# A change to a kernel

A Trainium2 kernel in raw Bass. Each change is traced through the code before it is run; then its result is given, and at the end why.

## The inputs

From the reference program:

~~~python
kernel_name = 'mk_gnn_ffn_d1_gnn_r32_80f084'
~~~

The reference program's inputs, by name, type and shape:

~~~text
x: float32 [3125, 256]
src: int32 [53125]
dst: int32 [53125]
edge_attr_16: float32 [53125, 16]
L0_gnn_ee_w1: float32 [5, 16, 256]
L0_gnn_ee_b1: float32 [5, 256]
L0_gnn_ee_w2: float32 [5, 256, 256]
L0_gnn_ee_b2: float32 [5, 256]
L0_gnn_eps: float32 [5]
L0_gnn_mlp_w1: float32 [5, 256, 512]
L0_gnn_mlp_b1: float32 [5, 512]
L0_gnn_bn1_g: float32 [5, 512]
L0_gnn_bn1_b: float32 [5, 512]
L0_gnn_mlp_w2: float32 [5, 512, 256]
L0_gnn_mlp_b2: float32 [5, 256]
L0_gnn_bn_g: float32 [5, 256]
L0_gnn_bn_b: float32 [5, 256]
L0_ffn_sW1: float32 [256, 256]
L0_ffn_sb1: float32 [256]
L0_ffn_sW2: float32 [256, 128]
L0_ffn_sb2: float32 [128]
L0_ffn_sW3: float32 [128, 256]
L0_ffn_sb3: float32 [256]
L0_ffn_eW1: float32 [4, 256, 128]
L0_ffn_eb1: float32 [4, 128]
L0_ffn_eW2: float32 [4, 128, 64]
L0_ffn_eb2: float32 [4, 64]
L0_ffn_eW3: float32 [4, 64, 256]
L0_ffn_eb3: float32 [4, 256]
L0_ffn_gW: float32 [256, 4]
L0_ffn_gb: float32 [4]
~~~

## The kernel

This version passes the check below. Parts that the changes do not touch are left out, as marked.

~~~python
import concourse.bass as bass
from concourse import mybir
from contextlib import ExitStack
F32 = mybir.dt.float32
F32R = mybir.dt.float32r
I32 = mybir.dt.int32
ALU = mybir.AluOpType
ACT = mybir.ActivationFunctionType
AX = mybir.AxisListType.X
ds = bass.ds
N, D, DE, L, E = 3125, 256, 16, 5, 53125
D2 = 2 * D
TP = 125
NT = N // TP
# ... lines 15 to 39 stand in the diff
    def __init__(self, eng, sem, base=0):
        self.eng, self.sem, self.base, self.n = eng, sem, base, 0
    def __call__(self, ins):
        self.n += 1
        ins.then_inc(self.sem, 1)
        self.eng.wait_ge(self.sem, self.base + self.n)
def gnn_moe_kernel(nc, x, src, dst, edge_attr, ee_w1, ee_b1, ee_w2, ee_b2, eps, mlp_w1, mlp_b1,
                   bn1_g, bn1_b, mlp_w2, mlp_b2, bn_g, bn_b, sW1, sb1, sW2, sb2, sW3, sb3,
                   eW1, eb1, eW2, eb2, eW3, eb3, gW, gb, out):
    ctx = ExitStack()
    with ctx:
        def sb(name, shape, dt=F32):
# ... lines 52 to 59 stand in the diff
        u = sb("u", [128, 4, N])
        u_flat = u[:, :, :].rearrange("p f n -> p (f n)")
        agg_flat = agg[:, :, :].rearrange("p t d -> p (t d)")
# ... lines 63 to 72 stand in the diff
        ones = sb("ones", [128, 128])
        part_id = sb("part_id", [128, 1])
        w1_high = sb("w1_high", [128, 1])
# ... lines 76 to 106 stand in the diff
        w1_l = sb("w1_l", [KA, D], F32R)
        w1_s = sb("w1_s", [KA, D], F32R)
        w2_raw = sb("w2_raw", [128, 2, D])
        w2_h = sb("w2_h", [128, 2, D], F32R)
# ... lines 111 to 114 left out
        at = sb("at", [KA, UN, GS], F32R)
        meta = sb("meta", [128, UN, 2, 2], I32)
        meta_f = meta[:, :, :, :].bitcast(F32)
        hid_h = sb("hid_h", [128, 2, 2, GS], F32R)
        hid_l = sb("hid_l", [128, 2, 2, GS], F32R)
        e_sb = sb("e_sb", [128, 4, 2, D])
# ... lines 121 to 143 left out
        lg = sb("lg", [128, NT, NE])
        pr = sb("pr", [128, NT, NE])
        rk = sb("rk", [128, NE, NT])
        cmp = sb("cmp", [128, NT])
# ... lines 148 to 163 stand in the diff
        h_rows, tab_made, tab_out = sem("h_rows"), sem("tab_made"), sem("tab_out")
        w_in, w_high, w_ready = sem("w_in"), sem("w_high"), sem("w_ready")
        m_in = sem("m_in")
        at_in = [sem(f"at_in{b}") for b in range(UN)]
        meta_in = [sem(f"meta_in{b}") for b in range(UN)]
        gathered = [sem(f"gathered{b}") for b in range(4)]
        mm1, mm2, mm3 = sem("mm1"), sem("mm2"), sem("mm3")
        hid_high, hid_low, e_out = sem("hid_high"), sem("hid_low"), sem("e_out")
        msg_high, msg_low, picked, added = sem("msg_high"), sem("msg_low"), sem("picked"), sem("added")
        z_tr, z_ev0, z_ev1 = sem("z_tr"), sem("z_ev0"), sem("z_ev1")
        u_mm, u_ev, bn1_ready = sem("u_mm"), sem("u_ev"), sem("bn1_ready")
        v_made, z2_mm, z2_ev, bn2_ready = sem("v_made"), sem("z2_mm"), sem("z2_ev"), sem("bn2_ready")
        zn_made, zn_tr = sem("zn_made"), sem("zn_tr")
        xr_in, y_made, y_tr, y_ev0, y_ev1 = sem("xr_in"), sem("y_made"), sem("y_tr"), sem("y_ev0"), sem("y_ev1")
        lg_mm, lg_ev, ex_ask, ex_done, w_made = (sem("lg_mm"), sem("lg_ev"), sem("ex_ask"),
                                                 sem("ex_done"), sem("w_made"))
        a_mm, a_ev, d_mm, d_ev = sem("a_mm"), sem("a_ev"), sem("d_mm"), sem("d_ev")
        out_made, out_done = sem("out_made"), sem("out_done")
# ... lines 182 to 194 left out
        def layer_norm(link, dve, a, o, asked, made):
            for t in range(NT):
                nc.vector.bn_stats(st_ln[0:TP, t, :], a[0:TP, t, :]).then_inc(link.sem, 1)
            link.n += NT
            dve.wait_ge(link.sem, link.base + link.n)
            for t in range(NT):
                nc.vector.bn_aggr(mv[0:TP, t, :], st_ln[0:TP, t, :]).then_inc(link.sem, 1)
            link.n += NT
            dve.wait_ge(link.sem, link.base + link.n)
            y = rsqrt(link, dve, mv[0:TP, :, 1], TP, NT, asked)
            for t in range(NT):
# ... lines 206 to 218 stand in the diff
                        sp.dma_start(vec_all[:, l, col:col + k],
                                     a[l, :].rearrange("(f p) -> p f", p=128)).then_inc(vec_in, 16)
                sp.dma_start(vec_all[:, :, V_EPS], eps.unsqueeze(0).to_broadcast([128, L])).then_inc(vec_in, 16)
                moe = [(sW1_s[:, :, :], sW1.rearrange("(k p) f -> p k f", p=128)),
# ... lines 223 to 225 left out
                       (gb_s[:, :], gb.unsqueeze(0).to_broadcast([128, NE])),
# ... lines 227 to 229 left out
                       (b_out[0:1, :], sb3.unsqueeze(0)),
                       (b_out[1:1 + NE, :], eb3)]
                for e in range(NE):
                    half = slice((e % 2) * EH2, (e % 2 + 1) * EH2)
                    moe += [(eW1_s[:, e, :, :], eW1[e, :, :].rearrange("(k p) f -> p k f", p=128)),
# ... lines 235 to 275 stand in the diff
                                 base=0, pattern=[[-1, 128]], channel_multiplier=1).then_inc(consts, 1)
                gp.affine_select(out=lower[:, :], in_=lower[:, :], compare_op=ALU.is_gt, fill=0.0,
                                 base=0, pattern=[[1, 128]], channel_multiplier=-1).then_inc(consts, 1)
                gp.affine_select(out=sel[:, :, :].rearrange("p q (r c) -> p q r c", r=2),
                                 in_=sel[:, :, :].rearrange("p q (r c) -> p q r c", r=2),
                                 compare_op=ALU.not_equal, fill=1.0, base=1,
                                 pattern=[[2, 2], [1, 2], [0, EH2]], channel_multiplier=-1).then_inc(consts, 1)
                gp.iota(iota_n[:, :], pattern=[[1, TP]], base=0, channel_multiplier=0,
                        allow_small_or_imprecise_dtypes=True).then_inc(consts, 1)
                gp.iota(part_id[:, :], pattern=[[0, 1]], base=0, channel_multiplier=1,
# ... lines 286 to 432 stand in the diff
            with eng.Fori(1, NIT - 1) as i:
                for b in range(UN):
                    step(i * UN + b, i, b)
            for b in range(UN):
                step((NIT - 1) * UN + b, NIT - 1, b)
        def is_past(g, k):
            return not isinstance(g, int) or g >= k
        def has(g, k):
            return not isinstance(g, int) or g + k < NG
        LAG, LAG_A = 4, 5
        GATHER_LAG = 3
        with nc.Block() as block:
            @block.sync
            def _(sp):
                with sp.Fori(0, L) as l:
                    sp.wait_ge(h_rows, (l + 1) * NT)
                    for k in range(4):
                        sp.dma_start(w1_raw[k * DE:(k + 1) * DE, :],
                                     ee_w1[ds(l, 1), :, :].rearrange("a k d -> (a k) d")).then_inc(w_in, 16)
                    for k in range(2):
                        sp.dma_start(w1_raw[4 * DE + k:4 * DE + k + 1, :], ee_b1[ds(l, 1), :]).then_inc(w_in, 16)
# ... lines 454 to 472 stand in the diff
                    for k in range(4):
                        sp.dma_start(m2[:, k, :], mlp_w2[ds(l, 1), k * 128:(k + 1) * 128, :]
# ... lines 475 to 482 stand in the diff
                    pool.wait_ge(tab_out, (l + 1) * 16)
                    pool.sem_inc(pool_pace)
                    def gather(g, i, b):
                        pool.wait_ge(meta_in[b], (l * NIT + i + 1) * 16)
                        pool.wait_ge(e_out, l * NG + g + 1)
                        pool.sem_inc(pool_pace)
                        for j in range(2):
                            nc.gpsimd.indirect_dma_start(
                                e_sb[:, b % 4, j, :], None, table,
                                bass.IndirectOffsetOnAxis(ap=meta[:, b, j, SRC:SRC + 1], axis=0),
                                compute_op=ALU.add).then_inc(gathered[b % 4], 16)
                    with pool.Fori(0, NIT) as i:
                        for b in range(UN):
                            gather(i * UN + b, i, b)
# ... lines 497 to 504 left out
            def _(act):
                with act.Fori(0, L) as l:
                    act.wait_ge(w_in, (l + 1) * 16 * 8)
                    nc.scalar.copy(w1_h[:, :], w1_raw[:, :]).then_inc(w_high, 1)
                    nc.scalar.copy(w2_h[:, :, :], w2_raw[:, :, :]).then_inc(w_high, 1)
# ... lines 510 to 512 left out
                    def hidden_high(g, b):
                        act.wait_ge(mm1, l * NG + g + 1)
# ... lines 515 to 518 left out
                    def evacuate(g, i, b):
                        act.wait_ge(mm2, l * NG + g + 1)
                        if is_past(g, 4):
                            act.wait_ge(msg_low, l * NG + g - 3)
                        nc.scalar.copy(e_sb[:, b % 4, :, :].rearrange("p a c -> p (a c)"), ps[:, 2 + b % 2, :])\
                            .then_inc(e_out, 1)
# ... lines 525 to 582 left out
            def _(dve):
                vc = nc.vector
                with dve.Fori(0, L) as l:
# ... lines 586 to 596 left out
                    link(vc.scalar_tensor_tensor(out=w1_s[:, :], in0=w1_l[:, :].bitcast(F32), scalar=w1_low[0:KA, :],
                                                 in1=w1_raw[:, :], op0=ALU.mult, op1=ALU.add))
                    vc.tensor_tensor(w2_l[:, :, :], w2_raw[:, :, :], w2_h[:, :, :].bitcast(F32),
                                     ALU.subtract).then_inc(w_ready, 1)
                    def hidden_low(g, b):
                        dve.wait_ge(hid_high, l * NG + g + 1)
                        vc.scalar_tensor_tensor(
                            out=hid_l[:, b, :, :].rearrange("p a c -> p (a c)"), in0=ps[:, b, :], scalar=0.0,
                            in1=hid_h[:, b, :, :].rearrange("p a c -> p (a c)").bitcast(F32), op0=ALU.max,
                            op1=ALU.subtract).then_inc(hid_low, 1)
                    def message_low(g, turn, b):
                        dve.wait_ge(meta_in[b], turn * 16)
                        if is_past(g, 2):
# ... lines 610 to 616 stand in the diff
                            out=msg_l[:, b % 2, :, :].rearrange("p a c -> p (a c)"),
                            in0=e_sb[:, b % 4, :, :].rearrange("p a c -> p (a c)"), scalar=0.0,
                            in1=msg_h[:, b % 2, :, :].rearrange("p a c -> p (a c)").bitcast(F32), op0=ALU.max,
                            op1=ALU.subtract).then_inc(msg_low, 1)
                    def add_sums(g, b):
                        t = dve.value_load(group_tile[0:1, ds(g, 1)], min_val=0, max_val=NT - 1)
                        dve.wait_ge(mm3, l * NG + g + 1)
                        if is_past(g, 1):
                            dve.wait_ge(added, l * NG + g)
                        dst_tile = agg[0:TP, ds(t, 1), :].rearrange("p a d -> p (a d)")
                        vc.tensor_tensor(dst_tile, dst_tile, ps[0:TP, 4 + b % 2, 0:D], ALU.add).then_inc(added, 1)
# ... lines 628 to 643 left out
                    for c, (t0, nt) in enumerate(CH):
# ... lines 645 to 648 left out
                        vc.tensor_copy(zT[:, c % 2, 1, 0:n], ps[:, 7, 0:n]).then_inc(z_ev1, 1)
                        for f in range(4):
                            dve.wait_ge(u_ev, l * NCH * 4 + c * 4 + f + 1)
                            last = vc.bn_stats(st1[:, f, c, :], u[:, f, t0 * TP:t0 * TP + n])
                    link(last)
                    dve.sem_inc(dve_pace)
                    for f in range(4):
                        last = vc.bn_aggr(mv[:, f, :], st1[:, f, :, :].rearrange("p c s -> p (c s)"))
                    link(last)
                    bn_affine(link, dve, 4, V_G1, V_BB1, l * 2 + 2, bn1_ready)
                    for c, (t0, nt) in enumerate(CH):
                        for f in range(2):
                            dve.wait_ge(z2_ev, l * NCH * 2 + c * 2 + f + 1)
                            last = vc.bn_stats(st2[:, f, c, :], z2[:, f, t0 * TP:(t0 + nt) * TP])
                    link(last)
                    dve.sem_inc(dve_pace)
                    for f in range(2):
                        last = vc.bn_aggr(mv[:, f, :], st2[:, f, :, :].rearrange("p c s -> p (c s)"))
                    link(last)
                    bn_affine(link, dve, 2, V_G2, V_BB2, l * 2 + 3, bn2_ready)
                    for t in range(NT):
                        dve.wait_ge(zn_tr, l * NT + t + 1)
                        last = vc.scalar_tensor_tensor(out=h[0:TP, t, :], in0=ps[0:TP, t % 4, 0:D],
# ... lines 672 to 677 left out
            def _(pe):
                with pe.Fori(0, L) as l:
                    pe.wait_ge(w_ready, l + 1)
                    def hidden(g, turn, b):
# ... lines 682 to 684 left out
                        for half in range(2):
                            last = nc.tensor.matmul(ps[:, b % 2, half * GS:(half + 1) * GS],
# ... lines 687 to 689 left out
                    def edge_out(g, b):
# ... lines 691 to 694 left out
                        for j in range(2):
                            terms = [(a, w, k) for k in range(2)
                                     for a, w in ((hid_h, w2_h), (hid_h, w2_l), (hid_l, w2_h))]
                            for n, (a, w, k) in enumerate(terms):
                                last = nc.tensor.matmul(ps[:, 2 + s, j * D:(j + 1) * D],
# ... lines 700 to 702 left out
                    def sums(g, b):
# ... lines 704 to 708 left out
                        for n, (j, m) in enumerate(((0, msg_h), (0, msg_l), (1, msg_h), (1, msg_l))):
                            last = nc.tensor.matmul(ps[0:TP, 4 + s, 0:D], pick[:, s, j, 0:TP], m[:, s, j, :],
# ... lines 711 to 724 left out
                    for c, (t0, nt) in enumerate(CH):
# ... lines 726 to 729 left out
                        for half in range(2):
                            for t in range(nt):
                                last = nc.tensor.transpose(ps[:, 6 + half, t * TP:(t + 1) * TP],
# ... lines 733 to 737 left out
                        for f in range(4):
                            if c >= 1:
                                pe.wait_ge(u_ev, l * NCH * 4 + (c - 1) * 4 + f + 1)
                            for k in range(2):
                                last = nc.tensor.matmul(ps[:, f, 0:n], m1[:, k, f * 128:(f + 1) * 128],
                                                        zT[:, c % 2, k, 0:n], start=(k == 0), stop=(k == 1))
                            last.then_inc(u_mm, 1)
                    for c, (t0, nt) in enumerate(CH):
# ... lines 746 to 749 left out
                        for f in range(2):
                            for k in range(4):
                                last = nc.tensor.matmul(ps[:, (c % 2) * 2 + f, 0:n], m2[:, k, f * 128:(f + 1) * 128],
                                                        v[:, c % 2, k, 0:n], start=(k == 0), stop=(k == 3))
                            last.then_inc(z2_mm, 1)
                    for c, (t0, nt) in enumerate(CH):
                        pe.wait_ge(zn_made, l * NCH * 2 + c * 2 + 2)
                        for t in range(t0, t0 + nt):
                            if t >= 4:
                                pe.wait_ge(h_rows, (l + 1) * NT + t - 3)
                            for f in range(2):
                                last = nc.tensor.transpose(ps[0:TP, t % 4, f * 128:(f + 1) * 128],
# ... lines 762 to 965 left out
~~~

## The check

Each version is built for the chip and then run in the instruction-level simulator with its race detector on. The run must end, and the outputs must be finite and agree with the reference within bounds. A version can fail by a data race, a semaphore race, a deadlock, NaN or inf, wrong values, a read of memory that it has not written, or a refusal by the build. The simulator fills memory that was never written with NaN and refuses most reads of bytes that still belong to an earlier tile. The race detector takes semaphore waits and drains, with what follows from them, as order. Queue order serves between TensorE's matmuls and transposes, except in the row-tile case below; on another engine it does not order a compute instruction's write after an earlier compute instruction's read, whatever the distance. It also counts as data races, when nothing orders them, two engines on one PSUM bank and 32-partition quadrant, reads included; two matmuls from different row tiles of one tiling mode into one bank and quadrant; and two Pool instructions in which different Q7 cores both read or both write the same 16 partitions, the cores being counted from each operand's start partition. A wait on an engine's compute instruction covers its earlier compute instructions. Most reads of SBUF or PSUM bytes last written under another tensor's name are refused, padding included.

## Change 1, to the kernel above

~~~diff
--- before.py
+++ after.py
@@ -15,25 +15,27 @@
 EC = E // TP
 GS = 256
 NG = (E + NT * (GS - 1)) // GS
-SLOTS = NG * GS
 UN = 8
 NIT = NG // UN
 assert NG % UN == 0 and N == NT * TP and E == EC * TP
 RW = 2 + DE
-SRC, DLOC, ATT = 0, 1, 2
+SRC, DST, ATT = 0, 1, 2
 EPS = 1e-5
 BIG = 3.0e38
 CH = [(t, min(4, NT - t)) for t in range(0, NT, 4)]
 NCH = len(CH)
 SB = 17
 NSB = EC // SB
-assert EC == SB * NSB
-FILL = 58
-NFILL = SLOTS // (128 * FILL)
-assert SLOTS == NFILL * 128 * FILL
-PK = 4
-NPK = NG // PK
-assert NG == PK * NPK and NPK % 2 == 0
+assert EC == SB * NSB and NSB % 2 == 1
+TAIL = GS
+Q = 4
+BLK = 128 * Q
+NBLK = -(-(E + TAIL) // (2 * BLK)) * 2
+EP = NBLK * BLK
+ATT_B = [(b, min(8, NBLK - b)) for b in range(0, NBLK, 8)]
+FULL = E // BLK
+FULL_P, REST = (E - FULL * BLK) // Q, E % Q
+assert REST > 0
 V_B1, V_G1, V_BB1, V_B2, V_G2, V_BB2, V_EPS, V_FLOOR, NV = 0, 4, 8, 12, 14, 16, 18, 19, 20
 NE, EH1, EH2, SH1, SH2 = 4, 128, 64, 256, 128
 class Link:
@@ -52,8 +54,9 @@
             return ctx.enter_context(nc.sbuf_tensor(name, shape, dt))
         def sem(name):
             return ctx.enter_context(nc.semaphore(name))
-        rec = nc.dram_tensor("slot_records", [SLOTS, RW], F32, kind="Internal").ap()
-        attr_t = nc.dram_tensor("attributes_t", [4 * DE, SLOTS], F32, kind="Internal").ap()
+        rec = nc.dram_tensor("edge_records", [E, RW], F32, kind="Internal").ap()
+        ends_d = nc.dram_tensor("edge_ends", [E + TAIL, 2], F32, kind="Internal").ap()
+        attr_t = nc.dram_tensor("attributes_t", [4 * DE, EP], F32, kind="Internal").ap()
         table = nc.dram_tensor("node_table", [N, D], F32, kind="Internal").ap()
         h = sb("h", [128, NT, D])
         agg = sb("agg", [128, NT, D])
@@ -63,10 +66,11 @@
         z2 = agg_flat[:, 0:2 * N].rearrange("p (f n) -> p f n", f=2)
         node_tab = u_flat[:, 0:NT * D].rearrange("p (t d) -> p t d", d=D)
         yT = u_flat[:, 0:2 * N].rearrange("p (f n) -> p f n", f=2)
-        attr_raw = u_flat[0:TP, 0:EC * DE].rearrange("p (c w) -> p c w", w=DE)
-        scratch = [u_flat[0:TP, EC * DE + k * EC:EC * DE + (k + 1) * EC] for k in range(11)]
-        dst_f, bucket, mask, prefix, rank, part, ones_c, dloc = scratch[:8]
-        src_i, dst_i, slot_i = (s.bitcast(I32) for s in scratch[8:])
+        ATT_W = NBLK * Q * DE
+        att_all = u_flat[:, 0:ATT_W].rearrange("p (b q w) -> p b q w", q=Q, w=DE)
+        scratch = [u_flat[0:TP, ATT_W + k * EC:ATT_W + (k + 1) * EC] for k in range(10)]
+        dst_f, bucket, mask, prefix, rank, part, ones_c = scratch[:7]
+        src_i, dst_i, place_i = (a.bitcast(I32) for a in scratch[7:])
         ident = sb("ident", [128, 128])
         iota_n = sb("iota_n", [128, TP])
         lower = sb("lower", [128, 128])
@@ -76,31 +80,39 @@
         w1_low = sb("w1_low", [128, 1])
         vec_all = sb("vec_all", [128, L, NV])
         vec = sb("vec", [128, NV])
-        counts = sb("counts", [128, NT])
-        cnt_i = sb("cnt_i", [128, NT], I32)
-        groups = sb("groups", [128, NT])
-        groups_end = sb("groups_end", [128, NT])
+        upto = sb("upto", [128, NT])
+        tile_part = sb("tile_part", [128, NT])
+        dst_next = sb("dst_next", [128, 1], I32)
+        dst_next_f = sb("dst_next_f", [128, 1])
+        breaks = sb("breaks", [128, 2])
+        unsorted = sb("unsorted", [1, 1], I32)
+        cnt = sb("cnt", [NT, 1])
+        cnt_i = sb("cnt_i", [NT, 1], I32)
+        groups = sb("groups", [NT, 1])
+        groups_end = sb("groups_end", [NT, 1])
+        slack = sb("slack", [NT, 1])
+        slack_b = sb("slack_b", [NT, 128])
+        ended = sb("ended", [NT, NG])
         offset = sb("offset", [128, NT])
-        gt_f = sb("gt_f", [1, NG])
-        g_iota = sb("g_iota", [1, NG])
+        g_iota = sb("g_iota", [128, NG])
+        first_f = sb("first_f", [1, NG])
+        first_edge = sb("first_edge", [1, NG], I32)
+        tile_base = sb("tile_base", [128, NG])
         group_tile = sb("group_tile", [1, NG], I32)
         def carve(*shape):
-            start = carve.at
-            size = 1
+            start, size = carve.at, 1
             for k in shape:
                 size *= k
             carve.at = start + size
             assert carve.at <= NT * D
-            letters = "abcd"[:len(shape)]
+            letters = "abcde"[:len(shape)]
             return agg_flat[:, start:carve.at].rearrange(
                 f"p ({' '.join(letters)}) -> p {' '.join(letters)}", **dict(zip(letters, shape)))
         carve.at = 0
-        clear = carve(FILL, RW)
         stage = carve(2, SB, RW)
         stage_ix = carve(2, SB).bitcast(I32)
-        att_in = carve(2, 2 * PK, RW)
-        att_hl = carve(2, 2 * PK, 2 * DE)
-        att_t = carve(2, PK * GS)[0:2 * DE, :, :]
+        ends = carve(EC, 2)
+        att_hl = carve(2, 4 * Q, 8 * DE)
         KA = 4 * DE + 2
         w1_raw = sb("w1_raw", [KA, D])
         w1_h = sb("w1_h", [KA, D], F32R)
@@ -148,16 +160,22 @@
         w5 = sb("w5", [128, NT, 1 + NE])
         sel = sb("sel", [1 + NE, 2, 128])
         wT = sb("wT", [1 + NE, 2, 500])
+        att_t = [e_sb[:, :, :, :].rearrange("p a b c -> p (a b c)"),
+                 v[:, :, :, :].rearrange("p a b c -> p (a b c)")]
+        pad = v[0:1, :, :, :].rearrange("p a b c -> p (a b c)")[:, 2048:2048 + 2 * TAIL]            .rearrange("p (n w) -> p n w", w=2)
         ps = ctx.enter_context(nc.psum_tensor("ps", [128, 8, 512], F32))
         edges_in, x_in, vec_in, moe_in = sem("edges_in"), sem("x_in"), sem("vec_in"), sem("moe_in")
         consts, pool_own = sem("consts"), sem("pool_own")
-        zeros_made, filled = sem("zeros_made"), sem("filled")
-        counts_made, sums_made, slots_made = sem("counts_made"), sem("sums_made"), sem("slots_made")
+        zeros_made, parts_made, parts_summed = sem("zeros_made"), sem("parts_made"), sem("parts_summed")
+        flag_made, groups_made, groups_summed = sem("flag_made"), sem("groups_made"), sem("groups_summed")
+        ended_made, ended_summed = sem("ended_made"), sem("ended_summed")
+        ends_made, ends_out, places_made = sem("ends_made"), sem("ends_out"), sem("places_made")
         pool_pace, dve_pace = sem("pool_pace"), sem("dve_pace")
-        staged = sem("staged")
+        staged, d_rank = sem("staged"), sem("d_rank")
+        staged_att = [sem(f"staged_att{b}") for b in range(2)]
         scattered = [sem(f"scattered{b}") for b in range(2)]
         d_pre, d_lay, d_moe = sem("d_pre"), sem("d_lay"), sem("d_moe")
-        att_loaded = [sem(f"att_loaded{b}") for b in range(2)]
+        att_loaded = [sem(f"att_loaded{k}") for k in range(len(ATT_B))]
         att_high, att_low, att_tr, att_ev = sem("att_high"), sem("att_low"), sem("att_tr"), sem("att_ev")
         att_out = [sem(f"att_out{b}") for b in range(2)]
         sqrt_ask, sqrt_done = sem("sqrt_ask"), sem("sqrt_done")
@@ -206,13 +224,59 @@
                 nc.vector.tensor_scalar(o[0:TP, t, :], a[0:TP, t, :], mv[0:TP, t, 0:1], y[0:TP, t:t + 1],
                                         ALU.subtract, ALU.mult).then_inc(made, 1)
         ctx.enter_context(nc.allow_non_contiguous_dma(reason="small vectors and slot records"))
+        def is_unsorted(eng):
+            eng.wait_ge(flag_made, 1)
+            return eng.value_load(unsorted[0:1, 0:1], min_val=0, max_val=E) > 0
+        def load_attributes(sp, a):
+            for k, (b0, nb) in enumerate(ATT_B):
+                for b in range(b0, min(b0 + nb, FULL)):
+                    sp.dma_start(att_all[:, b, :, :], a[b * BLK:(b + 1) * BLK, :]
+                                 .rearrange("(p q) w -> p q w", q=Q)).then_inc(att_loaded[k], 16)
+                if b0 <= FULL < b0 + nb:
+                    sp.dma_start(att_all[0:FULL_P, FULL, :, :], a[FULL * BLK:FULL * BLK + FULL_P * Q, :]
+                                 .rearrange("(p q) w -> p q w", q=Q)).then_inc(att_loaded[k], 16)
+                    sp.dma_start(att_all[FULL_P:FULL_P + 1, FULL, 0:REST, :], a[E - REST:E, :].unsqueeze(0))\
+                        .then_inc(att_loaded[k], 16)
+        def loads_of(k):
+            b0, nb = ATT_B[k]
+            return max(min(b0 + nb, FULL) - b0, 0) + (2 if b0 <= FULL < b0 + nb else 0)
+        def raw_of(k, half):
+            b0, nb = ATT_B[k]
+            b0, nb = b0 + half * nb // 2, nb // 2
+            return att_all[:, b0:b0 + nb, :, :].rearrange("p b q w -> p (b q) w").unsqueeze(2)\
+                .to_broadcast([128, nb * Q, 2, DE])
+        def hl_of(k, half):
+            return att_hl[:, k % 2, 0:ATT_B[k][1] // 2 * Q, half * 4 * DE:(half + 1) * 4 * DE]\
+                .rearrange("p k (a w) -> p k a w", a=2)
         with nc.Block() as block:
             @block.sync
             def _(sp):
                 sp.dma_start(dst_i, dst.rearrange("(p c) -> p c", p=TP)).then_inc(edges_in, 16)
+                sp.dma_start(dst_next[0:TP - 1, :], dst[EC:E].rearrange("(p c) -> p c", c=EC)[:, 0:1])\
+                    .then_inc(edges_in, 16)
                 sp.dma_start(src_i, src.rearrange("(p c) -> p c", p=TP)).then_inc(edges_in, 16)
-                sp.dma_start(attr_raw, edge_attr.rearrange("(p c) w -> p c w", p=TP)).then_inc(edges_in, 16)
                 sp.dma_start(h[0:TP, :, :], x.rearrange("(t p) d -> p t d", p=TP)).then_inc(x_in, 16)
+                sp.wait_ge(zeros_made, 3)
+                branch = is_unsorted(sp)
+                with sp.If(branch):
+                    att_p = edge_attr.rearrange("(p c) w -> p c w", p=TP)
+                    def stage_att(k, b):
+                        sp.dma_start(stage[0:TP, b, :, ATT:RW], att_p[:, ds(k * SB, SB), :])\
+                            .then_inc(staged_att[b], 16)
+                    stage_att(0, 0)
+                    stage_att(1, 1)
+                    with sp.Fori(1, NSB // 2) as i:
+                        for b in range(2):
+                            sp.wait_ge(scattered[b], i * 16 * SB)
+                            stage_att(2 * i + b, b)
+                    sp.wait_ge(scattered[0], NSB // 2 * 16 * SB)
+                    stage_att(NSB - 1, 0)
+                    sp.wait_ge(scattered[0], 16 * SB * ((NSB + 1) // 2))
+                    sp.wait_ge(scattered[1], 16 * SB * (NSB // 2))
+                    sp.dma_start(ends_d[0:E, :], rec[:, 0:ATT]).then_inc(ends_out, 16)
+                    load_attributes(sp, rec[:, ATT:RW])
+                with sp.Else():
+                    load_attributes(sp, edge_attr)
                 for l in range(L):
                     for col, k, a in ((V_B1, 4, mlp_b1), (V_G1, 4, bn1_g), (V_BB1, 4, bn1_b),
                                       (V_B2, 2, mlp_b2), (V_G2, 2, bn_g), (V_BB2, 2, bn_b)):
@@ -235,41 +299,19 @@
                             (eW2_s[:, e, half], eW2[e, :, :]),
                             (eW3_s[half, e // 2, :], eW3[e, :, :]),
                             (eb2_s[half, e // 2:e // 2 + 1], eb2[e, :].unsqueeze(1))]
-                sp.wait_ge(zeros_made, 2)
                 for o, i in moe:
                     sp.dma_start(o, i).then_inc(moe_in, 16)
                 sp.wait_ge(vec_in, 16 * (6 * L + 1))
                 sp.wait_ge(moe_in, 16 * len(moe))
-                sp.wait_ge(scattered[0], 16 * SB * ((NSB + 1) // 2))
-                sp.wait_ge(scattered[1], 16 * SB * (NSB // 2))
-                def load_att(it, b):
-                    sp.dma_start(att_in[:, b, :, :].rearrange("p (k j) w -> p k (j w)", k=PK),
-                                 rec[ds(it * PK * GS, PK * GS), :]
-                                 .rearrange("(k p j) w -> p k (j w)", k=PK, p=128)).then_inc(att_loaded[b], 16)
-                def store_att(it, b):
-                    sp.wait_ge(att_ev, it + 1)
-                    for half in range(2):
-                        sp.dma_start(attr_t[half * 2 * DE:(half + 1) * 2 * DE, ds(it * PK * GS, PK * GS)],
-                                     att_t[:, b, :]).then_inc(att_out[b], 16)
-                load_att(0, 0)
-                load_att(1, 1)
                 for b in range(2):
-                    store_att(b, b)
-                    load_att(b + 2, b)
-                with sp.Fori(1, NPK // 2 - 1) as i:
-                    for b in range(2):
-                        store_att(2 * i + b, b)
-                        load_att(2 * i + 2 + b, b)
-                for b in range(2):
-                    store_att(NPK - 2 + b, b)
-                for b in range(2):
-                    sp.wait_ge(att_out[b], 16 * NPK)
+                    sp.wait_ge(att_out[b], 32 * ((len(ATT_B) + 1 - b) // 2))
+                sp.wait_ge(ends_out, 32)
             @block.gpsimd
             def _(pool):
                 gp = nc.gpsimd
-                gp.memset(ident[:, :], 0.0).then_inc(pool_own, 1)
                 gp.memset(lower[:, :], 1.0).then_inc(pool_own, 1)
                 gp.memset(ones[:, :], 1.0).then_inc(pool_own, 1)
+                gp.memset(ident[:, :], 0.0).then_inc(pool_own, 1)
                 gp.memset(sel[:, :, :], 0.0).then_inc(pool_own, 1)
                 pool.wait_ge(pool_own, 4)
                 gp.affine_select(out=ident[:, :], in_=ident[:, :], compare_op=ALU.not_equal, fill=1.0,
@@ -286,147 +328,186 @@
                         allow_small_or_imprecise_dtypes=True).then_inc(consts, 1)
                 gp.iota(g_iota[:, :], pattern=[[1, NG]], base=0, channel_multiplier=0,
                         allow_small_or_imprecise_dtypes=True).then_inc(consts, 1)
-                pool.wait_ge(filled, 16 * NFILL)
-                def scatter(k, b):
-                    pool.wait_ge(staged, 4 * (k + 1))
-                    pool.sem_inc(pool_pace)
-                    for c in range(SB):
-                        gp.indirect_dma_start(rec, bass.IndirectOffsetOnAxis(ap=stage_ix[0:TP, b, c:c + 1], axis=0),
-                                              stage[0:TP, b, c, :], None).then_inc(scattered[b], 16)
-                with pool.Fori(0, NSB // 2) as i:
-                    scatter(2 * i, 0)
-                    scatter(2 * i + 1, 1)
-                scatter(NSB - 1, 0)
+                branch = is_unsorted(pool)
+                with pool.If(branch):
+                    def scatter(k, b, turn):
+                        pool.wait_ge(staged, 3 * (k + 1))
+                        pool.wait_ge(staged_att[b], 16 * turn)
+                        pool.sem_inc(pool_pace)
+                        for c in range(SB):
+                            gp.indirect_dma_start(
+                                rec, bass.IndirectOffsetOnAxis(ap=stage_ix[0:TP, b, c:c + 1], axis=0),
+                                stage[0:TP, b, c, :], None).then_inc(scattered[b], 16)
+                    with pool.Fori(0, NSB // 2) as i:
+                        scatter(2 * i, 0, i + 1)
+                        scatter(2 * i + 1, 1, i + 1)
+                    scatter(NSB - 1, 0, NSB // 2 + 1)
             @block.scalar
             def _(act):
-                act.wait_ge(zeros_made, 2)
-                fill = rec.rearrange("(c p r) w -> c p r w", c=NFILL, p=128)
-                for c in range(NFILL):
-                    act.dma_start(fill[c], clear[:, :, :]).then_inc(filled, 16)
-                act.wait_ge(edges_in, 48)
-                act.wait_ge(slots_made, 1)
-                def stage_block(k, b):
-                    cols = ds(k * SB, SB)
-                    o = stage[0:TP, b, :, :]
-                    nc.scalar.copy(o[:, :, ATT:RW], attr_raw[:, cols, :]).then_inc(staged, 1)
-                    nc.scalar.copy(o[:, :, DLOC], dloc[:, cols]).then_inc(staged, 1)
-                    nc.scalar.copy(o[:, :, SRC].bitcast(I32), src_i[:, cols]).then_inc(staged, 1)
-                    nc.scalar.copy(stage_ix[0:TP, b, :], slot_i[:, cols]).then_inc(staged, 1)
-                stage_block(0, 0)
-                stage_block(1, 1)
-                with act.Fori(1, NSB // 2) as i:
-                    for b in range(2):
-                        act.wait_ge(scattered[b], i * 16 * SB)
-                        stage_block(2 * i + b, b)
-                act.wait_ge(scattered[0], NSB // 2 * 16 * SB)
-                stage_block(NSB - 1, 0)
+                act.wait_ge(zeros_made, 3)
+                act.dma_start(ends_d[E:E + TAIL, :].unsqueeze(0), pad).then_inc(ends_out, 16)
+                branch = is_unsorted(act)
+                with act.If(branch):
+                    act.wait_ge(places_made, 1)
+                    def stage_block(k, b):
+                        cols = ds(k * SB, SB)
+                        o = stage[0:TP, b, :, :]
+                        nc.scalar.copy(o[:, :, DST], dst_f[:, cols]).then_inc(staged, 1)
+                        nc.scalar.copy(o[:, :, SRC].bitcast(I32), src_i[:, cols]).then_inc(staged, 1)
+                        nc.scalar.copy(stage_ix[0:TP, b, :], place_i[:, cols]).then_inc(staged, 1)
+                    stage_block(0, 0)
+                    stage_block(1, 1)
+                    with act.Fori(1, NSB // 2) as i:
+                        for b in range(2):
+                            act.wait_ge(scattered[b], i * 16 * SB)
+                            stage_block(2 * i + b, b)
+                    act.wait_ge(scattered[0], NSB // 2 * 16 * SB)
+                    stage_block(NSB - 1, 0)
+                with act.Else():
+                    act.wait_ge(ends_made, 2)
+                    act.dma_start(ends_d[0:E, :].rearrange("(p c) w -> p c w", p=TP), ends[0:TP, :, :])\
+                        .then_inc(ends_out, 16)
                 sqrt_for(act, TP, NT, 1)
-                def high_part(it, b, turn, first):
-                    act.wait_ge(att_loaded[b], turn * 16)
-                    if not first:
-                        act.wait_ge(att_tr, it - 1)
-                    nc.scalar.copy(att_hl[:, b, :, 0:DE].bitcast(F32R), att_in[:, b, :, ATT:RW]).then_inc(att_high, 1)
-                def evacuate(it, b, turn, first):
-                    act.wait_ge(att_tr, it + 1)
-                    if not first:
-                        act.wait_ge(att_out[b], (turn - 1) * 32)
-                    nc.scalar.copy(att_t[:, b, :], ps[0:2 * DE, 2 * b:2 * b + 2, :]
-                                   .rearrange("p a c -> p (a c)")).then_inc(att_ev, 1)
-                for b in range(2):
-                    high_part(b, b, 1, True)
-                    evacuate(b, b, 1, True)
-                with act.Fori(1, NPK // 2) as i:
-                    for b in range(2):
-                        high_part(2 * i + b, b, i + 1, False)
-                        evacuate(2 * i + b, b, i + 1, False)
+                def high_part(k):
+                    b0, nb = ATT_B[k]
+                    act.wait_ge(att_loaded[k], 16 * loads_of(k))
+                    if k >= 2:
+                        act.wait_ge(att_tr, k - 1)
+                    for half in range(2):
+                        nc.scalar.copy(hl_of(k, half)[..., 0:DE].bitcast(F32R), raw_of(k, half)).then_inc(att_high, 1)
+                def evacuate(k):
+                    b, (b0, nb) = k % 2, ATT_B[k]
+                    act.wait_ge(att_tr, k + 1)
+                    if k >= 2:
+                        act.wait_ge(att_out[b], k // 2 * 32)
+                    nc.scalar.copy(att_t[b][:, 0:nb // 2 * BLK].rearrange("p (r c q) -> p r c q", c=128, q=Q),
+                                   ps[:, 4 * b:4 * b + nb // 2, :].rearrange("p r (q c) -> p r c q", q=Q))\
+                        .then_inc(att_ev, 1)
+                    act.wait_ge(att_ev, k + 1)
+                    for half in range(2):
+                        start, width = (b0 + half * nb // 2) * BLK, nb // 2 * BLK
+                        act.dma_start(attr_t[:, start:start + width],
+                                      att_t[b][half * 64:(half + 1) * 64, 0:width]).then_inc(att_out[b], 16)
+                high_part(0)
+                for k in range(len(ATT_B)):
+                    if k + 1 < len(ATT_B):
+                        high_part(k + 1)
+                    evacuate(k)
             @block.vector
             def _(dve):
                 vc = nc.vector
                 link = Link(dve, d_pre)
-                link(vc.memset(clear[:, :, :], 0.0))
-                vc.memset(clear[:, :, DLOC], -1.0).then_inc(zeros_made, 1)
                 vc.memset(eW2_s[:, :, :], 0.0).then_inc(zeros_made, 1)
+                vc.memset(att_all[:, FULL:NBLK, :, :], 0.0).then_inc(zeros_made, 1)
+                link(vc.memset(pad[:, :, SRC], 0.0))
+                vc.memset(pad[:, :, DST], float(2 * N)).then_inc(zeros_made, 1)
                 vc.memset(at[4 * DE:KA, :, :].bitcast(F32), 1.0).then_inc(d_pre, 1)
-                vc.memset(ones_c, 1.0).then_inc(d_pre, 1)
-                vc.memset(bucket, 0.0).then_inc(d_pre, 1)
-                vc.memset(counts[:, :], 0.0).then_inc(d_pre, 1)
-                link.n += 4
+                vc.memset(breaks[:, :], 0.0).then_inc(d_pre, 1)
+                vc.memset(tile_part[:, :], 0.0).then_inc(d_pre, 1)
+                link.n += 3
                 dve.wait_ge(d_pre, link.n)
                 dve.wait_ge(edges_in, 48)
+                vc.tensor_copy(dst_next_f[0:TP - 1, :], dst_next[0:TP - 1, :]).then_inc(d_pre, 1)
+                link.n += 1
                 link(vc.tensor_copy(dst_f, dst_i))
-                for b in range(1, NT):
-                    link(vc.scalar_tensor_tensor(out=bucket, in0=dst_f, scalar=float(b * TP), in1=bucket,
-                                                 op0=ALU.is_ge, op1=ALU.add))
-                link(vc.scalar_tensor_tensor(out=dloc, in0=bucket, scalar=-float(TP), in1=dst_f,
-                                             op0=ALU.mult, op1=ALU.add))
-                link(vc.memset(rank, 0.0))
+                link(vc.tensor_tensor(bucket[:, 0:EC - 1], dst_f[:, 0:EC - 1], dst_f[:, 1:EC], ALU.is_gt))
+                vc.tensor_reduce(breaks[0:TP, 0:1], bucket[:, 0:EC - 1], AX, ALU.add).then_inc(d_pre, 1)
+                vc.tensor_tensor(breaks[0:TP - 1, 1:2], dst_f[0:TP - 1, EC - 1:EC], dst_next_f[0:TP - 1, :],
+                                 ALU.is_gt).then_inc(d_pre, 1)
                 for b in range(NT):
-                    link(vc.tensor_scalar(mask, bucket, float(b), None, ALU.is_equal))
-                    link(vc.tensor_tensor_scan(prefix, ones_c, mask, 0.0, ALU.mult, ALU.add))
-                    link(vc.tensor_copy(counts[0:TP, b:b + 1], prefix[:, EC - 1:EC]))
-                    link(vc.tensor_tensor(part, mask, prefix, ALU.mult))
-                    last = vc.tensor_tensor(rank, rank, part, ALU.add)
-                    if b < NT - 1:
-                        link(last)
-                last.then_inc(counts_made, 1)
-                dve.wait_ge(sums_made, 1)
-                link(vc.tensor_scalar(cnt_i[:, :], ps[:, 1, 0:NT], float(GS - 1), None, ALU.add))
+                    m = (mask, prefix)[b % 2]
+                    vc.tensor_scalar(m, dst_f, float((b + 1) * TP), 0.0, ALU.is_lt, ALU.add,
+                                     accum_out=upto[0:TP, b:b + 1]).then_inc(d_pre, 1)
+                link.n += 2 + NT
+                dve.wait_ge(d_pre, link.n)
+                link(vc.tensor_tensor(breaks[:, 0:1], breaks[:, 0:1], breaks[:, 1:2], ALU.add))
+                vc.tensor_copy(tile_part[0:TP, 0:1], upto[0:TP, 0:1]).then_inc(parts_made, 1)
+                vc.tensor_tensor(tile_part[0:TP, 1:NT], upto[0:TP, 1:NT], upto[0:TP, 0:NT - 1],
+                                 ALU.subtract).then_inc(parts_made, 1)
+                vc.tensor_copy(ends[0:TP, :, DST], dst_f).then_inc(ends_made, 1)
+                vc.tensor_copy(ends[0:TP, :, SRC].bitcast(I32), src_i).then_inc(ends_made, 1)
+                dve.wait_ge(parts_summed, 1)
+                vc.tensor_copy(unsorted[:, :], ps[0:1, 1, 0:1]).then_inc(flag_made, 1)
+                link(vc.tensor_copy(cnt[:, :], ps[0:NT, 0, 0:1]))
+                link(vc.tensor_scalar(cnt_i[:, :], cnt[:, :], float(GS - 1), None, ALU.add))
                 link(vc.tensor_scalar(cnt_i[:, :], cnt_i[:, :], GS.bit_length() - 1, None,
                                       ALU.logical_shift_right))
-                link(vc.tensor_copy(groups[:, :], cnt_i[:, :]))
-                link(vc.tensor_tensor_scan(groups_end[:, :], ones[:, 0:NT], groups[:, :], 0.0,
-                                           ALU.mult, ALU.add))
-                link(vc.tensor_tensor(offset[:, :], groups_end[:, :], groups[:, :], ALU.subtract))
-                link(vc.tensor_scalar(offset[:, :], offset[:, :], float(GS), -1.0, ALU.mult, ALU.add))
-                link(vc.tensor_tensor(offset[:, :], offset[:, :], ps[:, 0, 0:NT], ALU.add))
-                for b in range(NT):
-                    link(vc.tensor_scalar(part, bucket, float(b), offset[0:TP, b:b + 1], ALU.is_equal, ALU.mult))
-                    link(vc.tensor_tensor(rank, rank, part, ALU.add))
-                vc.tensor_copy(slot_i, rank).then_inc(slots_made, 1)
-                link(vc.memset(gt_f[:, :], 0.0))
-                for b in range(NT - 1):
-                    link(vc.scalar_tensor_tensor(out=gt_f[:, :], in0=g_iota[:, :], scalar=groups_end[0:1, b:b + 1],
-                                                 in1=gt_f[:, :], op0=ALU.is_ge, op1=ALU.add))
-                link(vc.tensor_copy(group_tile[:, :], gt_f[:, :]))
+                vc.tensor_copy(groups[:, :], cnt_i[:, :]).then_inc(groups_made, 1)
+                dve.wait_ge(groups_made, 1)
+                link(vc.scalar_tensor_tensor(out=slack[:, :], in0=groups[:, :], scalar=-float(GS), in1=cnt[:, :],
+                                             op0=ALU.mult, op1=ALU.add))
+                link(vc.tensor_scalar(slack_b[:, :], ones[0:NT, :], slack[:, 0:1], None, ALU.mult))
+                dve.wait_ge(groups_summed, 1)
+                link(vc.tensor_tensor(groups_end[:, :], groups[:, :], ps[0:NT, 3, 0:1], ALU.add))
+                vc.tensor_scalar(ended[:, :], g_iota[0:NT, :], groups_end[:, 0:1], None, ALU.is_ge)\
+                    .then_inc(ended_made, 1)
+                dve.wait_ge(ended_summed, 1)
+                link(vc.scalar_tensor_tensor(out=first_f[:, :], in0=g_iota[0:1, :], scalar=float(GS),
+                                             in1=ps[0:1, 4, 0:NG], op0=ALU.mult, op1=ALU.add))
+                link(vc.tensor_scalar(first_edge[:, :], first_f[:, :], float(E), None, ALU.min))
+                link(vc.tensor_scalar(group_tile[:, :], ps[0:1, 5, 0:NG], float(NT - 1), None, ALU.min))
+                link(vc.tensor_scalar(tile_base[:, :], ps[:, 5, 0:NG], float(NT - 1), -float(TP), ALU.min, ALU.mult))
                 link(vc.tensor_scalar(w1_low[:, :], part_id[:, :], float(4 * DE), None, ALU.is_equal))
                 link(vc.tensor_scalar(w1_high[:, :], part_id[:, :], float(2 * DE), None, ALU.is_lt))
                 link(vc.tensor_tensor(w1_high[:, :], w1_high[:, :], w1_low[:, :], ALU.add))
                 link(vc.tensor_scalar(w1_low[:, :], w1_high[:, :], -1.0, 1.0, ALU.mult, ALU.add))
+                branch = is_unsorted(dve)
+                with dve.If(branch):
+                    chain = Link(dve, d_rank)
+                    chain(vc.memset(ones_c, 1.0))
+                    chain(vc.memset(bucket, 0.0))
+                    chain(vc.memset(rank, 0.0))
+                    for b in range(1, NT):
+                        chain(vc.scalar_tensor_tensor(out=bucket, in0=dst_f, scalar=float(b * TP), in1=bucket,
+                                                      op0=ALU.is_ge, op1=ALU.add))
+                    chain(vc.memset(offset[:, :], -1.0))
+                    chain(vc.tensor_tensor(offset[0:TP, :], offset[0:TP, :], ps[0:TP, 2, 0:NT], ALU.add))
+                    chain(vc.tensor_tensor(offset[0:TP, 1:NT], offset[0:TP, 1:NT], ps[0:TP, 6, 0:NT - 1], ALU.add))
+                    for b in range(NT):
+                        chain(vc.tensor_scalar(mask, bucket, float(b), None, ALU.is_equal))
+                        chain(vc.tensor_tensor_scan(prefix, ones_c, mask, 0.0, ALU.mult, ALU.add))
+                        chain(vc.tensor_scalar(prefix, prefix, offset[0:TP, b:b + 1], None, ALU.add))
+                        chain(vc.tensor_tensor(part, mask, prefix, ALU.mult))
+                        chain(vc.tensor_tensor(rank, rank, part, ALU.add))
+                    vc.tensor_copy(place_i, rank).then_inc(places_made, 1)
                 dve.wait_ge(vec_in, 16 * (6 * L + 1))
                 link(vc.tensor_scalar(vec_all[:, :, V_EPS], vec_all[:, :, V_EPS], 1.0, None, ALU.add))
                 link(vc.memset(vec_all[:, :, V_FLOOR], 0.0))
                 link(vc.memset(vec_all[:, L - 1:L, V_FLOOR], -BIG))
                 dve.wait_ge(x_in, 16)
                 layer_norm(link, dve, h, h, 1, h_rows)
-                def low_part(it, b):
-                    dve.wait_ge(att_high, it + 1)
-                    vc.tensor_tensor(att_hl[:, b, :, DE:2 * DE], att_in[:, b, :, ATT:RW], att_hl[:, b, :, 0:DE],
-                                     ALU.subtract).then_inc(att_low, 1)
-                with dve.Fori(0, NPK // 2) as i:
-                    for b in range(2):
-                        low_part(2 * i + b, b)
+                for k, (b0, nb) in enumerate(ATT_B):
+                    for half in range(2):
+                        dve.wait_ge(att_high, 2 * k + half + 1)
+                        hl = hl_of(k, half)
+                        vc.tensor_tensor(hl[..., DE:2 * DE], raw_of(k, half), hl[..., 0:DE], ALU.subtract)\
+                            .then_inc(att_low, 1)
             @block.tensor
             def _(pe):
-                pe.wait_ge(counts_made, 1)
+                pe.wait_ge(parts_made, 2)
                 pe.wait_ge(consts, 6)
-                nc.tensor.matmul(ps[:, 0, 0:NT], lower[:, :], counts[:, :], start=True, stop=True)
-                nc.tensor.matmul(ps[:, 1, 0:NT], ones[:, :], counts[:, :], start=True, stop=True)\
-                    .then_inc(sums_made, 1)
-                pe.wait_ge(slots_made, 1)
-                def transposes(it, b, first):
-                    pe.wait_ge(att_low, it + 1)
-                    if not first:
-                        pe.wait_ge(att_ev, it - 1)
-                    for q in range(2 * PK):
-                        c = q * 128
-                        last = nc.tensor.transpose(ps[0:2 * DE, 2 * b + c // 512, c % 512:c % 512 + 128],
-                                                   att_hl[:, b, q, :], ident[:, :])
+                nc.tensor.matmul(ps[0:NT, 0, 0:1], tile_part[0:TP, :], ones[0:TP, 0:1], start=True, stop=True)
+                nc.tensor.matmul(ps[0:1, 1, 0:1], breaks[:, 0:1], ones[:, 0:1], start=True, stop=True)
+                nc.tensor.matmul(ps[:, 2, 0:NT], lower[:, :], tile_part[:, :], start=True, stop=True)
+                nc.tensor.matmul(ps[:, 6, 0:NT], ones[0:TP, :], upto[0:TP, :], start=True, stop=True)\
+                    .then_inc(parts_summed, 1)
+                pe.wait_ge(groups_made, 1)
+                nc.tensor.matmul(ps[0:NT, 3, 0:1], lower[0:NT, 0:NT], groups[:, :], start=True, stop=True)\
+                    .then_inc(groups_summed, 1)
+                pe.wait_ge(ended_made, 1)
+                nc.tensor.matmul(ps[:, 4, 0:NG], slack_b[:, :], ended[:, :], start=True, stop=True)
+                nc.tensor.matmul(ps[:, 5, 0:NG], ones[0:NT, :], ended[:, :], start=True, stop=True)\
+                    .then_inc(ended_summed, 1)
+                for k, (b0, nb) in enumerate(ATT_B):
+                    b = k % 2
+                    pe.wait_ge(att_low, 2 * k + 2)
+                    if k >= 2:
+                        pe.wait_ge(att_ev, k - 1)
+                    for r in range(nb // 2):
+                        for q in range(Q):
+                            last = nc.tensor.transpose(ps[:, 4 * b + r, q * 128:(q + 1) * 128],
+                                                       att_hl[:, b, r * Q + q, :], ident[:, :])
                     last.then_inc(att_tr, 1)
-                for b in range(2):
-                    transposes(b, b, True)
-                with pe.Fori(1, NPK // 2) as i:
-                    for b in range(2):
-                        transposes(2 * i + b, b, False)
         def groups_loop(eng, step):
             for b in range(UN):
                 step(b, 0, b)
@@ -454,19 +535,22 @@
                     sp.dma_start(w2_raw[:, :, :], ee_w2[ds(l, 1), :, :].rearrange("a (k p) d -> p (a k) d", p=128))\
                         .then_inc(w_in, 16)
                     sp.dma_start(b2_all[:, :], ee_b2[ds(l, 1), :].to_broadcast([128, D])).then_inc(w_in, 16)
-                    def attributes(g, i, b):
+                    def first_of(g):
+                        return sp.value_load(first_edge[0:1, ds(g, 1)], min_val=0, max_val=E)
+                    def attributes(g, b, first):
                         if is_past(g, UN):
                             sp.wait_ge(mm1, l * NG + g - (UN - 1))
-                        sp.dma_start(at[0:4 * DE, b, :].bitcast(F32), attr_t[:, ds(g * GS, GS)]).then_inc(at_in[b], 16)
-                    def slots(g, i, b):
+                        sp.dma_start(at[0:4 * DE, b, :].bitcast(F32), attr_t[:, ds(first, GS)]).then_inc(at_in[b], 16)
+                    def edge_ends(g, b, first):
                         if is_past(g, UN):
                             sp.wait_ge(picked, l * NG + g - (UN - 1))
                             sp.wait_ge(msg_high, l * NG + g - (UN - 1))
-                        sp.dma_start(meta[:, b, :, :].bitcast(F32), rec[ds(g * GS, GS), 0:ATT]
-                                     .rearrange("(p j) w -> p j w", j=2)).then_inc(meta_in[b], 16)
+                        sp.dma_start(meta[:, b, :, :].bitcast(F32), ends_d[ds(first, GS), :]
+                                     .rearrange("(j p) w -> p j w", j=2)).then_inc(meta_in[b], 16)
                     for b in range(UN):
-                        attributes(b, 0, b)
-                        slots(b, 0, b)
+                        first = first_of(b)
+                        attributes(b, b, first)
+                        edge_ends(b, b, first)
                     for k in range(2):
                         sp.dma_start(m1[:, k, :], mlp_w1[ds(l, 1), k * 128:(k + 1) * 128, :]
                                      .rearrange("a p f -> (a p) f")).then_inc(m_in, 16)
@@ -475,8 +559,9 @@
                                      .rearrange("a p f -> (a p) f")).then_inc(m_in, 16)
                     with sp.Fori(1, NIT) as i:
                         for b in range(UN):
-                            attributes(i * UN + b, i, b)
-                            slots(i * UN + b, i, b)
+                            first = first_of(i * UN + b)
+                            attributes(i * UN + b, b, first)
+                            edge_ends(i * UN + b, b, first)
             @block.gpsimd
             def _(pool):
                 with pool.Fori(0, L) as l:
@@ -610,7 +695,8 @@
                             dve.wait_ge(mm3, l * NG + g - 1)
                         for j in range(2):
                             p = vc.tensor_scalar(pick[:, b % 2, j, 0:TP], iota_n[:, :],
-                                                 meta_f[:, b, j, DLOC:DLOC + 1], None, ALU.is_equal)
+                                                 meta_f[:, b, j, DST:DST + 1], tile_base[:, ds(g, 1)],
+                                                 ALU.subtract, ALU.is_equal)
                         p.then_inc(picked, 1)
                         dve.wait_ge(msg_high, l * NG + g + 1)
                         vc.scalar_tensor_tensor(
~~~

### Trace

1. The hunks, in order.
   - Constants: `SLOTS`, `FILL` and `PK` go. `DLOC` becomes `DST`. `TAIL`, `Q`, `BLK`, `NBLK`, `EP`, `ATT_B`, `FULL`, `FULL_P` and `REST` arrive.
   - DRAM: `rec` is now [E, RW], `ends_d` is new, and `attr_t` is EP wide.
   - Overlays: `att_all` and ten scratch rows in `u`; `stage`, `ends` and `att_hl` in `agg`; `att_t` and `pad` in `e_sb` and `v`.
   - Small tiles: `breaks`, `cnt`, `slack_b`, `ended`, `first_edge`, `tile_base`, `unsorted`. Semaphores: `flag_made`, `ends_out`, `staged_att`, `att_loaded[k]` and others.
   - First block: each of SP, Pool, ACT and DVE branches on `unsorted`; PE uses banks 0 to 6, then transposes into 0-3 and 4-7.
   - Layers: SP loads `first_edge` and reads `attr_t` and `ends_d` at it; `pick` subtracts `DST` and compares with `tile_base`.

2. Constants. NG = 59500 // 256 = 232 = 29*8. NBLK = ceil(53381/1024)*2 = 106 and EP = 54272. `ATT_B` has 14 entries, thirteen of 8 blocks and (104, 2). FULL = 103, the remainder is 389, FULL_P = 97 and REST = 1. NSB = 25 is odd, so the assert holds.

3. Do the overlays fit? `u` has 12500 words; 6784 + 4250 = 11034. `agg` has 6400; 612 + 34 + 850 + 4096 = 5592. `att_t` needs 2048 words, which `e_sb` has. `v` is indexed [2, 4, up to 500], so it holds about 4000, and `pad` takes 2048 to 2560, clear of `att_t[1]`. Is `v` F32R, making the DMA a cast? `m2` is loaded without a bitcast and multiplies `v`, which points to F32. SBUF growth is a few 928-byte rows; the total cannot be formed.

4. DVE preamble. `link(pad SRC)` gives `d_pre` 1, three memsets give 4, and `link.n += 3` agrees. `zeros_made` reaches exactly 3, and SP and ACT wait for 3, so the zeroing of blocks 103-105 precedes SP's loads into block 103. `edges_in` 48 is three DMAs: `dst_i`, `dst_next` (124 rows), `src_i`. `breaks` partitions 125-127 were zeroed.

5. The 25 counting instructions write `mask` and `prefix` in turn with no wait. Is that a race? Nothing reads either before the wait on `link.n += 2 + NT`, so no write follows a read; only write after write on DVE remains, with one instruction between. The Trainium skill says the next DVE op, unless it starts early by not being held, begins after the pipe drains; the check names write after read as unordered, not this. It stays a small risk. `upto` columns are disjoint and all are covered by the wait.

6. Prefix matmuls. `lower[k, m]` is 1 for m > k, so it gives exclusive sums. Bank 0 holds per-tile counts on 25 partitions, bank 1 the break count, bank 2 sums over earlier partitions, bank 6 cumulative counts. PE waits `parts_made` 2 and `consts` 6 (three selects, three iotas). DVE touches banks 0 and 1 after `parts_summed`; PE then writes bank 3 after `groups_made`, and 4 and 5 after `ended_made`. DVE reads each only after its `_summed` wait, so no bank is shared at one time. Each DVE instruction has one PSUM tensor input.

7. Group starts. `slack` = cnt - 256*groups, and bank 4 sums it over ended tiles. `first_f` = 256g + that sum is the first sorted edge of group g. Past the last used group it is E plus a multiple of 256, capped at E. The tile is capped at 24. `first + 256` is at most 53381, exactly the rows of `ends_d` and below EP. Pad has DST 6250, and iota - 6250 never equals -3000, so nothing is picked; its SRC 0 is a legal row. A group overrunning its tile reads edges whose DST misses the compare.

8. Slot mapping. The old code put record 2p+j in `attr_t` column j*128+p with meta `(p j)`. The new `attr_t` is in edge order and meta is `(j p)`, so column j*128+p and meta[p, j] are the same edge.

9. Attribute transposes. `att_all[p, b, q]` is edge 512b+4p+q. PSUM column q*128+c is rewritten as `r c q`, which is edge order. Rows 0-63 hold half 0 as hi, lo, hi, lo, and rows 64-127 half 1. For (104, 2) each half is one block. `loads_of(12)` = 7 + 2 = 9 and `loads_of(13)` = 0, where the data is the memset already covered by `zeros_made`. Every column of `attr_t` to 54272 is written.

10. Pipeline. `high_part(k)` waits `att_tr` k-1, so transposes k-2 have read `att_hl[k%2]`. PE waits `att_ev` k-1 before rewriting its four banks. ACT waits `att_out[b]` k//2*32, the exact total of the earlier DMAs from that buffer, and waits `att_ev` k+1 before its own DMA. Can transposes 0 hit a bank DVE still reads? `att_low` comes after DVE's waits on all those reads, the branch included. SP ends on 32*7 for each buffer. Operands have three free dims, which the skill's three 3-D patterns for `tensor_tensor` allow. ACT's half 1 and DVE's half 0 use disjoint columns.

11. Unsorted branch. Place = prefix - 1 + bank 2 + bank 6 of the previous tile, each link waited. `staged` gets 3 per block, and Pool waits 3*(k+1). `staged_att[b]` 16*turn has one DMA outstanding, since SP waits `scattered[b]` i*272 before refilling. Block 24 goes through slot 0 after 12*272. All E records land before SP reads `rec`, at 13*272 and 12*272. The copy `ends_d` from `rec` has 53125 runs; five engines divide that, about 10626 descriptors each, below the limit.
   ACT no longer waits `edges_in`; `places_made` comes after DVE's wait on it.

12. Sorted branch. `ends` is complete at `ends_made` 2, and ACT stores it. `ends_out` totals 32 in either branch: pad plus one copy. All engines take the same branch from one flag written before `flag_made`.

13. Deadlock? SP's branch needs only `dst`, `dst_next` and `src`, already issued. DVE waits `vec_in` only after its branch, so SP held on `scattered` does not hold `places_made` back. ACT's `sqrt_for` follows staging, and SP has no need of it before `vec_in`. No cycle.

14. Layers. `pick`: iota - DST == -125*tile, both pointer scalars F32, which share a dtype as the skill requires. `tile_base[:, ds(g, 1)]` is a scalar at a register offset; whether the builder accepts it is not printed, though `agg` is already addressed so. `first_of` is a `value_load` like the one in `add_sums`. The WAR waits on `at` and `meta` are kept.

15. Weighing. No fault was followed to a failure. The riskiest new access is PE's reuse of banks 0-6 for transposes, closed by `pe.wait_ge(att_low, 2 * k + 2)`. Residual doubt lies in the unwaited `mask`/`prefix` rewrites and in builder forms (`Else`, the register-offset scalar). The forecast is a pass.

Verdict before the run: it passes the check (chance of passing: 77 in 100).

### Result

The version failed with a data race.

~~~text
RaceCondition: Single-core race (core 0)
WRITE(u) without proper synchronization with prior op WRITE(u) which is DVE instruction #13, but this WRITE is only synchronized with DVE instructions through #10.
Prior Instruction I-845 : DVE TensorScalarPtr out=[dt.float32@u_set+7634:[[12500, 125], [1, 425]], dt.float32@upto_set:[[25, 125], [1, 1]]] in=[dt.float32@u_set+6784:[[12500, 125], [1, 425]], 125, 0] op0=AluOpType.is_lt reverse0=False op1=AluOpType.add reverse1=False apply_transpose=False is_tensor_scalar_addr=False is_scalar_tensor_tensor=False is_tensor_tensor_scan=False negate_second_output=False  update:S[d_pre]++1
Current Instruction I-847 : DVE TensorScalarPtr out=[dt.float32@u_set+7634:[[12500, 125], [1, 425]], dt.float32@upto_set+2:[[25, 125], [1, 1]]] in=[dt.float32@u_set+6784:[[12500, 125], [1, 425]], 375, 0] op0=AluOpType.is_lt reverse0=False op1=AluOpType.add reverse1=False apply_transpose=False is_tensor_scalar_addr=False is_scalar_tensor_tensor=False is_tensor_tensor_scan=False negate_second_output=False  update:S[d_pre]++1
~~~

## Trying a fix

The prior write, DVE #13, is the counting instruction for b = 0 (compare value 125); the current one is b = 2 (375, `upto` column 2). Both write their full output to `u` at 7634 = 6784 + 2*425, which is `mask`. The last wait before them follows the `bucket` comparison, #10; #11 and #12 fill `breaks`, then #13 to #15 run unwaited. The line `m = (mask, prefix)[b % 2]` thus reuses a row without order, and `prefix` does the same from b = 3. Step 5 saw this pair but took it for harmless. A completion wait must stand between writes of one row. Linking each instruction supplies it without needing 25 separate rows in `u`; the two `breaks` increments must be counted before the loop.

~~~diff
--- before.py
+++ after.py
@@ -415,10 +415,9 @@
                 vc.tensor_tensor(breaks[0:TP - 1, 1:2], dst_f[0:TP - 1, EC - 1:EC], dst_next_f[0:TP - 1, :],
                                  ALU.is_gt).then_inc(d_pre, 1)
+                link.n += 2
                 for b in range(NT):
                     m = (mask, prefix)[b % 2]
-                    vc.tensor_scalar(m, dst_f, float((b + 1) * TP), 0.0, ALU.is_lt, ALU.add,
-                                     accum_out=upto[0:TP, b:b + 1]).then_inc(d_pre, 1)
-                link.n += 2 + NT
-                dve.wait_ge(d_pre, link.n)
+                    link(vc.tensor_scalar(m, dst_f, float((b + 1) * TP), 0.0, ALU.is_lt, ALU.add,
+                                          accum_out=upto[0:TP, b:b + 1]))
                 link(vc.tensor_tensor(breaks[:, 0:1], breaks[:, 0:1], breaks[:, 1:2], ALU.add))
                 vc.tensor_copy(tile_part[0:TP, 0:1], upto[0:TP, 0:1]).then_inc(parts_made, 1)
~~~

Each counting instruction is now waited before the next, so both rows are rewritten only after the earlier write has completed. The first link waits for the two `breaks` increments as well, and `d_pre` still rises by 2 + 25, so later counts hold. No space is added. The risk is a second fault behind this early one: the branches, the overlays in `u` and `v`, or the register-offset scalar. Other printed rewrites in the preamble are linked. Chance of passing: 77 in 100.

The patched version passed the check.

The run confirms that ordering the rewrites of `mask` and `prefix` removes the report and that the new `d_pre` count holds; the patched version was not run on a chip. The patch cures the race but adds more order than needed: neighbouring turns write different rows, and a wait on the write two turns back would do. The text before the patch says that step 5 took the pair for harmless; the step in fact wrote "It stays a small risk."

## Why change 1 failed

The rule comes from the check and the message: waits and drains give order, and between compute instructions queue order serves only TensorE's matmuls and transposes, the row-tile case apart. Two DVE writes to one place therefore need a wait or a drain between them, whether or not anything reads the bytes in between.

A chip would lose nothing through this pair. `mask` and `prefix` are only dumps here: the loop's results go to separate `upto` columns, and the unsorted branch rewrites both under waits before reading them. Only the checker objects.

The trace in hindsight. Step 5 found the exact spot and weighed it wrongly: "only write after write on DVE remains, with one instruction between", and "the check names write after read as unordered, not this". It took silence about write after write as permission. The check grants queue order to TensorE alone and counts semaphore waits and drains as order. Every DVE write to these two rows in the replaced code went through `link(...)`, for example `link(vc.tensor_scalar(mask, bucket, float(b), None, ALU.is_equal))`.

The step also leaned on the pipeline flush, though it noted itself that an op which is not held starts early; the checker does not count that flush as order. Setting the last wait value before the loop, 7, against the increment of b = 0, which brings `d_pre` to 10, would have shown the gap. Step 15 then listed this as residual doubt where the checker makes it certain, since no wait stands between the two writes on any schedule. It also named PE's reuse of banks 0-6 as the riskiest new access, and forecast a pass; the reported fault was in the rewrites instead.

To carry over. When a chain of linked instructions on an engine other than TensorE is loosened into a batch with one wait at the end, check every output for another write or a read of the same bytes within the batch, unread dump operands included. Under this checker, alternating two buffers still needs a wait or a drain that covers the write two turns back.
